# A change to a kernel

A Trainium2 kernel in raw Bass. Each change is traced through the code before it is run; then its result is given, and at the end why.

## The inputs

The reference program's inputs, by name, type and shape:

~~~text
x: float32 [64, 64, 128]
ctx_512: float32 [64, 64, 64]
itok_BxS2xS_0_7: int32 [64, 64, 64]
L0_attn_W_in: float32 [128, 256]
L0_attn_conv_x_w: float32 [128, 1, 4]
L0_attn_conv_x_b: float32 [128]
L0_attn_conv_z_w: float32 [128, 1, 4]
L0_attn_conv_z_b: float32 [128]
L0_attn_W_q: float32 [128, 96]
L0_attn_W_k: float32 [128, 96]
L0_attn_W_v: float32 [128, 192]
L0_attn_W_g: float32 [128, 192]
L0_attn_W_gk: float32 [128, 4]
L0_attn_W_b: float32 [128, 4]
L0_attn_b_b: float32 [4]
L0_attn_A_log: float32 [4]
L0_attn_dt_bias: float32 [4]
L0_attn_g_norm_w: float32 [48]
L0_attn_W_so: float32 [192, 128]
L0_attn_W_out: float32 [256, 128]
L0_xattn_ln1_g: float32 [128]
L0_xattn_ln1_b: float32 [128]
L0_xattn_ln2_g: float32 [128]
L0_xattn_ln2_b: float32 [128]
L0_xattn_a1_wq: float32 [16, 128, 32]
L0_xattn_a1_wk: float32 [16, 128, 32]
L0_xattn_a1_wv: float32 [16, 128, 32]
L0_xattn_a1_li1_w: float32 [512, 128]
L0_xattn_a1_li1_b: float32 [128]
L0_xattn_a1_lnx_g: float32 [128]
L0_xattn_a1_lnx_b: float32 [128]
L0_xattn_a1_lny_g: float32 [128]
L0_xattn_a1_lny_b: float32 [128]
L0_xattn_a1_ln3_g: float32 [128]
L0_xattn_a1_ln3_b: float32 [128]
L0_xattn_a1_li2_w: float32 [128, 512]
L0_xattn_a1_li2_b: float32 [512]
L0_xattn_a1_li3_w: float32 [512, 128]
L0_xattn_a1_li3_b: float32 [128]
L0_xattn_a2_wq: float32 [16, 128, 32]
L0_xattn_a2_wk: float32 [16, 64, 32]
L0_xattn_a2_wv: float32 [16, 64, 32]
L0_xattn_a2_li1_w: float32 [512, 128]
L0_xattn_a2_li1_b: float32 [128]
L0_xattn_a2_lnx_g: float32 [128]
L0_xattn_a2_lnx_b: float32 [128]
L0_xattn_a2_lny_g: float32 [64]
L0_xattn_a2_lny_b: float32 [64]
L0_xattn_a2_ln3_g: float32 [128]
L0_xattn_a2_ln3_b: float32 [128]
L0_xattn_a2_li2_w: float32 [128, 512]
L0_xattn_a2_li2_b: float32 [512]
L0_xattn_a2_li3_w: float32 [512, 128]
L0_xattn_a2_li3_b: float32 [128]
L0_ffn_in_proj_w: float32 [384, 128]
L0_ffn_in_proj_b: float32 [384]
L0_ffn_out_w: float32 [128, 128]
L0_ffn_out_b: float32 [128]
L0_ffn_gate_w: float32 [8, 128]
L0_ffn_gate_b: float32 [8]
L0_ffn_w1: float32 [8, 512, 128]
L0_ffn_b1: float32 [8, 512]
L0_ffn_w2: float32 [8, 128, 512]
L0_ffn_b2: float32 [8, 128]
L0_ffn_ln1_g: float32 [128]
L0_ffn_ln1_b: float32 [128]
L0_ffn_ln2_g: float32 [128]
L0_ffn_ln2_b: float32 [128]
L1_attn_w_qkv: float32 [128, 384]
L1_attn_w_out: float32 [128, 128]
L1_attn_b_out: float32 [128]
L1_xattn_proj_in: float32 [8, 256, 128]
L1_xattn_proj_out: float32 [8, 128, 256]
L1_ffn_Wg: float32 [128, 8]
L1_ffn_W1: float32 [8, 128, 512]
L1_ffn_b1: float32 [8, 512]
L1_ffn_W2: float32 [8, 512, 128]
L1_ffn_b2: float32 [8, 128]
~~~

## The kernel

This version passes the check below. Parts that the changes do not touch are left out, as marked.

~~~python
from contextlib import ExitStack
import numpy as np
import concourse.bass as bass
from concourse import mybir
F32 = mybir.dt.float32
I32 = mybir.dt.int32
ALU = mybir.AluOpType
ACT = mybir.ActivationFunctionType
AX = mybir.AxisListType.X
EPS = 1e-5
NEG = -1e30
NT = 2
W = 128 * NT
NB = 2 * NT
NG = 32 // NT
NS = 4
NP = 8 // NS
TL = 1
class Op:
    def __init__(self, eng, fn, waits, sem=None):
        self.eng, self.fn, self.waits, self.sem = eng, fn, waits, sem
        self.used = False
        self.n = None
class Queues:
    ENG = ("pe", "act", "dve", "pool", "sp")
    def __init__(self):
        self.q = {e: [] for e in self.ENG}
        self.clock = {e: 0.0 for e in self.ENG}
        self.latest = 0.0
    def put(self, eng, fn, *waits, sem=None, ns=150):
        flat = []
        def add(w):
            if w is None:
                return
            if isinstance(w, Op):
                w.used = True
                flat.append(w)
            else:
                for x in w:
                    add(x)
        add(waits)
        op = Op(eng, fn, flat, sem)
        self.q[eng].append(op)
        start = max([self.clock[eng]] + [w.t + 60 for w in flat])
        self.clock[eng] = start + ns
        op.t = start + ns + (2000 if sem else 0)
        self.latest = max(self.latest, op.t)
        return op
    def number(self):
        for e in self.ENG:
            n = 0
            for op in self.q[e]:
                if op.sem is None and op.used:
                    n += 1
                    op.n = n
    def emit(self, eng, handle, sems):
        seen = {}
        for op in self.q[eng]:
            need = {}
            for w in op.waits:
                key = w.eng if w.sem is None else w.sem
                val = w.n if w.sem is None else 16
                if need.get(key, 0) < val:
                    need[key] = val
# ... lines 65 to 68 left out
            ins = op.fn(handle)
            if op.sem is not None:
                ins.then_inc(sems[op.sem], 16)
            elif op.used:
                ins.then_inc(sems[eng], 1)
def columns(parts):
    at, out = 0, {}
    for name, n in parts:
        out[name] = (at, n)
        at += n
    return out, at
CST, CST_N = columns([
    ("ident", 128), ("le", 128), ("sl", 128), ("nm0", 128), ("nm1", 128), ("nm2", 128), ("nm3", 128), ("nn", 128),
    ("later", 64), ("causal", 64), ("m32", 4), ("m8", 16), ("m24", 4), ("tri", 64), ("half", 1), ("one", 1), ("eids", 8),
])
COL, COL_N = columns([
    ("cxw", 4), ("cxb", 1), ("czw", 4), ("czb", 1),
    ("a1_xg", 1), ("a1_xb", 1), ("a1_yg", 1), ("a1_yb", 1), ("a1_3g", 1), ("a1_3b", 1), ("a1_li2b", 4),
    ("a2_xg", 1), ("a2_xb", 1), ("a2_yg", 1), ("a2_yb", 1), ("a2_3g", 1), ("a2_3b", 1), ("a2_li2b", 4),
    ("ipb", 2), ("f_b1", 32), ("g_b1", 32), ("f_b2", 128), ("g_b2", 128),
])
ROW, ROW_N = columns([
    ("ln1g", 128), ("ln1b", 128), ("a1_li1b", 128), ("a1_li3b", 128), ("ln2g", 128), ("ln2b", 128),
    ("a2_li1b", 128), ("a2_li3b", 128), ("vb", 128), ("outb", 128), ("f1g", 128), ("f1b", 128), ("f2g", 128), ("f2b", 128),
    ("bout", 128), ("gnw", 48), ("dtb", 8), ("alog", 4), ("gateb", 8),
])
WA, WA_N = columns([
# ... lines 96 to 99 left out
WS, WS_N = columns([("ip", 384), ("fo", 128), ("fg", 8), ("qkv", 384), ("lo", 128), ("wg", 8)])
WM_N = 8192
WX_N = 4096
def build(nc, x, ctx, itok, cst, col, row, wa, ws, wf, wx, wl, out):
    Q = Queues()
    put = Q.put
    es = ExitStack()
    with es:
        def sb(name, cols, dt=F32):
            return es.enter_context(nc.sbuf_tensor(name, [128, cols], dt))
        X = sb("X", 32 * 128)
# ... lines 111 to 116 left out
        EA = sb("EA", 4)
        AR_N = 35200
        AR = sb("AR", AR_N)
        PS = es.enter_context(nc.psum_tensor("PS", [128, 8, 512], F32))
        names = list(Queues.ENG)
        dma_names = []
        def c(name, a=0, b=None):
            o, n = CST[name]
            return Cs[:, o + a:o + (n if b is None else b)]
        def cl(name, j=0):
            o, n = COL[name]
            return Cl[:, o + j:o + j + 1]
        def rw(name):
            o, n = ROW[name]
            return Rw[:, o:o + n]
        def w_a(name):
            o, n = WA[name]
            return R0[:, o:o + n]
        def w_s(name):
            o, n = WS[name]
            return Wsm[:, o:o + n]
        ID = c("ident")
        def dma(dst, src, *waits):
            name = f"d{len(dma_names)}"
            dma_names.append(name)
            return put("sp", lambda e: e.dma_start(dst, src), *waits, sem=name)
        def cost(eng, o):
            n = 1
            for d in o.shape[1:]:
                n *= d
            return {"act": 190 + 0.83 * n, "dve": 90 + 1.04 * n, "pool": 130 + 1.2 * n}[eng]
        def mm(o, l, r, start, stop, *w):
            return put("pe", lambda e: e.matmul(o, l, r, start=start, stop=stop), *w, ns=1.67 * max(int(np.prod(r.shape[1:])), 64))
        def tr(o, i, *w):
            n = i.shape[0]
            return put("pe", lambda e: e.transpose(o, i, ID[0:n, 0:n]), *w, ns=107)
        def act(o, i, f, *w, bias=0.0, scale=1.0):
            return put("act", lambda e: e.activation(o, i, f, bias=bias, scale=scale), *w, ns=cost("act", o))
        def tt(eng, o, a, b, op, *w):
            return put(eng, lambda e: e.tensor_tensor(o, a, b, op), *w, ns=cost(eng, o))
        def ts(eng, o, a, s1, s2, op0, op1, *w):
            if op1 is None:
                return put(eng, lambda e: e.tensor_scalar(o, a, s1, None, op0), *w, ns=cost(eng, o))
            return put(eng, lambda e: e.tensor_scalar(o, a, s1, s2, op0, op1), *w, ns=cost(eng, o))
        def stt(o, a, s, b, op0, op1, *w):
            return put("dve", lambda e: e.scalar_tensor_tensor(out=o, in0=a, scalar=s, in1=b, op0=op0, op1=op1), *w, ns=cost("dve", o))
        def red(o, a, op, *w):
            return put("dve", lambda e: e.tensor_reduce(o, a, AX, op), *w, ns=cost("dve", a))
        def cp(eng, o, a, *w):
            if eng == "act":
                return act(o, a, ACT.Copy, *w)
            return put(eng, lambda e: e.tensor_copy(o, a), *w, ns=cost(eng, o))
        def bc(ap, dim, n):
            return ap.unsqueeze(dim).broadcast_to(list(ap.shape[:dim]) + [n] + list(ap.shape[dim:]))
        class Slot:
            def __init__(self, i):
                self.i = i
                self.turn = 0
                self.t = 0.0
                self.free = [[] for _ in range(NP)]
                self.end = []
                self.base, self.size = 0, 0
                self.at = 0
            def one(self):
                b = self.turn % NP
                self.turn += 1
                return b, PS[:, NP * self.i + b, :], self.free[b]
            def two(self):
                if self.turn % 2:
                    self.turn += 1
                b = self.turn % NP
                self.turn += 2
                p = NP * self.i + b
                return b, PS[:, p:p + 2, :].rearrange("p a n -> p (a n)"), self.free[b] + self.free[b + 1]
            def read(self, b, tok, n=1):
                for j in range(n):
                    self.free[b + j] = [tok] if isinstance(tok, Op) else list(tok)
            def reset(self):
                self.at = self.base
            def buf(self, n):
                a = self.at
                self.at += n
                assert self.at <= self.base + self.size, (self.at - self.base, self.size)
                return AR[:, a:a + n]
# ... lines 201 to 212 left out
        def stats(src, n, st, mv, rs, *w):
            last = []
            for t in range(n):
                a = put("dve", lambda e, t=t: e.bn_stats(st[:, t, :], src[:, t, :]), *w)
                last.append(a)
            ag = [put("dve", lambda e, t=t: e.bn_aggr(mv[:, t, :], st[:, t, :]), last[t]) for t in range(n)]
            a = ts("pool", rs, mv[:, :, 1], EPS, None, ALU.add, None, ag)
            half = c("half").broadcast_to([128, n])
            b = tt("pool", rs, rs, half, ALU.pow, a, t_cst)
            return ag[-1], b
        def norm(dst, src, n, mv, rs, *w, eng="dve"):
            return [ts(eng, dst[:, t, :], src[:, t, :], mv[:, t, 0:1], rs[:, t:t + 1], ALU.subtract, ALU.mult, *w)
                    for t in range(n)]
        def v3(ap, a):
            return ap.rearrange("p (a b) -> p a b", a=a)
        def flip(s, src, waits, outs):
            b, ps, fr = s.one()
            n = src.shape[2]
            ps = ps[:, 0:W]
            for t in range(NT):
                last = tr(ps[0:n, 128 * t:128 * t + 128], src[:, t, :], fr, waits[t] if len(waits) == NT else waits, t_cst)
            done = []
            for eng, o, sc, bi, w in outs:
                if sc is None:
                    done.append(cp(eng, o, ps[0:n, :], last, w))
                elif eng == "act":
                    done.append(act(o, ps[0:n, :], ACT.Identity, last, w, t_col, done[-1:], bias=bi, scale=sc))
                else:
                    done.append(ts(eng, o, ps[0:n, :], sc, bi, ALU.mult, ALU.add, last, w, t_col, done[-1:]))
            s.read(b, done)
            return done
        class Small:
            def __init__(self, s):
                self.st = v3(s.buf(6 * NT), NT)
                self.mv = v3(s.buf(2 * NT), NT)
                self.rs = s.buf(NT)
        def quad(s, g, D, qm, q_done, kF, k_done, V, v_done, B, oT, scale, mode):
            NA = 2 * NB
            qv = qm.rearrange("p (b j s) -> p b j s", b=NB, j=4)
            b, S, fr = s.one()
            for p in range(2):
                for i in range(NB):
                    last = mm(S[:, p * W + i * 64:p * W + i * 64 + 64],
                              qv[:, i, 2 * p:2 * p + 2, :].rearrange("p j s -> p (j s)"),
                              kF[:, 64 * i:64 * i + 64], True, True, fr, q_done, k_done)
            B["qm_free"] = [last]
            yield
            P, mx, sm = B["P"], B["mx"], B["sm"]
            S3 = S.rearrange("p (a t) -> p a t", t=64)
            P3 = P.rearrange("p (a t) -> p a t", t=64)
            if mode == "causal":
                a = tt("dve", P3, S3, bc(c("causal"), 1, NA), ALU.add, last, B["P_free"])
                s.read(b, a)
                m = red(mx, P3, ALU.max, a, B["mx_free"])
                a = tt("pool", P3, P3, bc(mx, 2, 64), ALU.subtract, m)
            else:
                m = red(mx, S3, ALU.max, last, B["mx_free"])
                a = tt("dve", P3, S3, bc(mx, 2, 64), ALU.subtract, m, B["P_free"])
                s.read(b, a)
# ... lines 272 to 275 left out
            r = red(sm, P3, ALU.add, e, B["sm_free"])
            if mode == "later":
                e = tt("pool", P3, P3, bc(c("later"), 1, NA), ALU.mult, r)
            r = put("dve", lambda e_: e_.reciprocal(sm, sm), r)
            yield
            b, T, fr = s.one()
            for i in range(NB):
                last = tr(T[:, 128 * i:128 * i + 128], P[:, 128 * i:128 * i + 128], fr, e)
            B["P_free"] = [last, r]
            yield
            PT = B["PT"]
            t0 = cp("act", PT, T, last, B["PT_free"])
            s.read(b, t0)
            yield
            banks = [s.one() for _ in range(2)]
            for be in range(2):
                b, O, fr = banks[be]
                for p in range(2):
                    for i in range(NT):
                        col0 = (i * 2 + p) * 2 * D
                        last = mm(O[:, col0:col0 + 2 * D],
                                  PT[64 * be:64 * be + 64, p * W + i * 128:p * W + i * 128 + 128],
                                  V[64 * be:64 * be + 64, i, (4 * g + 2 * p) * D:(4 * g + 2 * p + 2) * D],
                                  True, True, fr, t0, v_done)
            B["PT_free"] = [last]
            yield
            h0 = 0 if D == 32 else 4 * g
            done = []
            for be in range(2):
                b, O, fr = banks[be]
                part = []
                for pi in range(2):
                    i0 = O[64 * pi:64 * pi + 64, 0:4 * NT * D].rearrange(
                        "p (i a h d) -> p i a h d", i=NT, a=2, h=2)[:, :, :, pi, :]
                    o0 = oT[64 * be:64 * be + 64, :, :].rearrange(
                        "p i (h d) -> p i h d", d=D)[:, :, h0 + pi:h0 + pi + 3:2, :]
                    r0 = sm[64 * pi:64 * pi + 64, :].rearrange("p (a i e) -> p i a e", a=2, i=NT)[:, :, :, be]
                    part.append(tt("dve", o0, i0, bc(r0, 3, D), ALU.mult, last, r, B["oT_free"]))
                s.read(b, part)
                done += part
            B["sm_free"] = done
            B["o_done"] = done
            yield
        def attn_bufs(s):
            return {"P": s.buf(2 * W), "mx": s.buf(2 * NB), "sm": s.buf(2 * NB), "PT": s.buf(2 * W),
                    "P_free": [], "mx_free": [], "sm_free": [], "PT_free": [], "qm_free": [], "oT_free": []}
        def mha(s, pf, xin, xin_done, xb, B, U, mode, ystuff):
            sm = U["small"]
            zx, zy = U["zx"], U["zy"]
            ag, rs = stats(xin, NT, sm.st, sm.mv, sm.rs, xin_done)
            yield
            nz = norm(U["z"], xin, NT, sm.mv, sm.rs, ag, rs)
            t_xb = tt("pool", xb, xin, bc(rw(pf + "_li1b"), 1, NT), ALU.add, xin_done, t_row, U["xb_free"])
            yield
            outs = [("act", zx, cl(pf + "_xg"), cl(pf + "_xb"), U["z_free"])]
            if ystuff is None:
                outs.append(("dve", zy, cl(pf + "_yg"), cl(pf + "_yb"), U["z_free"]))
            d = flip(s, U["z"], nz, outs)
            t_zx = d[0]
            if ystuff is None:
                t_zy = d[1]
                KY = 128
            else:
                yT, t_y = ystuff
                t_zy = flip(s, yT, t_y, [("act", zy[0:64, :], cl(pf + "_yg")[0:64], cl(pf + "_yb")[0:64], U["z_free"])])[0]
                KY = 64
            yield
            V = v3(U["V"], NT)
            v_done = []
            for t in range(NT):
                b, ps, fr = s.one()
                m = mm(ps, zy[0:KY, 128 * t:128 * t + 128], w_a(pf + "_wv")[0:KY, :], True, True, fr, t_zy, t_wa1)
                v_done.append(cp("act" if t % 2 else "dve", V[:, t, :], ps, m))
                s.read(b, v_done[-1])
            yield
            k_free, oF_done = [], []
            for g in range(4):
                b, ps, fr = s.one()
                ps = ps[:, 0:W]
                m = mm(ps, w_a(pf + "_wq")[:, 128 * g:128 * g + 128], zx, True, True, fr, t_zx, t_wa1)
                qv = U["qm"].rearrange("p (b j s) -> p b j s", b=NB, j=4)
                q_done = []
                for j in range(4):
                    i0 = ps.rearrange("p (b s) -> p b s", b=NB)
                    if g % 2:
                        q_done.append(act(qv[:, :, j, :], i0, ACT.Copy, m, B["qm_free"], scale=c("m32", j, j + 1)))
                    else:
                        q_done.append(ts("dve", qv[:, :, j, :], i0, c("m32", j, j + 1), None, ALU.mult, None, m, B["qm_free"]))
                s.read(b, q_done)
                b, ps, fr = s.one()
                ps = ps[:, 0:W]
                m = mm(ps, w_a(pf + "_wk")[0:KY, 128 * g:128 * g + 128], zy[0:KY, :], True, True, fr, t_zy)
                k_done = cp("act", U["kF"], ps, m, B["qm_free"])
                s.read(b, k_done)
                yield
                oT = U["oT"]
                yield from quad(s, g, 32, U["qm"], q_done, U["kF"], k_done, V, v_done, B, oT, 32 ** -0.5, mode)
                b, ps, fr = s.one()
                for t in range(NT):
                    m = tr(ps[:, 128 * t:128 * t + 128], oT[:, t, :], fr, B["o_done"])
                B["oT_free"] = [m]
                yield
                oF_done.append(cp("act", U["oF"][:, W * g:W * g + W], ps[:, 0:W], m))
                s.read(b, oF_done[-1])
                yield
            b, ps, fr = s.one()
# ... lines 382 to 394 left out
            yield
            t_zx = flip(s, U["z"], nz, [("act", zx, cl(pf + "_3g"), cl(pf + "_3b"), [])])[0]
            yield
            h = U["oF"]
            h_done = []
            for f in range(4):
                b, ps, fr = s.one()
                ps = ps[:, 0:W]
                mh = mm(ps, w_a(pf + "_li2")[:, 128 * f:128 * f + 128], zx, True, True, fr, t_zx)
                h_done.append(act(h[:, W * f:W * f + W], ps, ACT.Gelu, mh, m, bias=cl(pf + "_li2b", f)))
                s.read(b, h_done[-1])
# ... lines 406 to 413 left out
        def delta(s, G):
# ... lines 415 to 418 left out
            xF = s.buf(W)
            pad = [v3(s.buf(NB * 68), NB) for _ in range(2)]
            cv = [s.buf(W) for _ in range(2)]
            qk = v3(s.buf(NT * 288), NT)
# ... lines 423 to 428 left out
            AT = [s.buf(512) for _ in range(TL)]
            MT = [s.buf(512) for _ in range(TL)]
            XX = [s.buf(512) for _ in range(TL)]
            XT = [s.buf(512) for _ in range(TL)]
            PP = [s.buf(512) for _ in range(TL)]
            ET = [s.buf(512) for _ in range(TL)]
            UU = [s.buf(192) for _ in range(TL)]
            RR = [s.buf(192) for _ in range(TL)]
# ... lines 437 to 511 left out
            for slot_i, off, eng in ((0, 192, "act"), (1, 0, "dve")):
                b, ps, fr = s.one()
                for t in range(NT):
                    m = tr(ps[0:96, 128 * t:128 * t + 128], qk[:, t, off:off + 96], fr, t_kb, a_n)
                kq_done.append(cp(eng, kqv[0:96, :, slot_i, :], v3(ps[:, 0:W], NT)[0:96], m))
                s.read(b, kq_done[-1])
            b, ps, fr = s.one()
# ... lines 519 to 521 left out
            for h in range(4):
                o_, i_, s_ = kmv[0:96, :, h, :], v3(ps[:, 0:W], NT)[0:96], c("m24", h, h + 1)[0:96]
                if G % 2:
                    km_done.append(act(o_, i_, ACT.Copy, m, scale=s_))
                else:
                    km_done.append(ts("dve", o_, i_, s_, None, ALU.mult, None, m))
            s.read(b, km_done)
# ... lines 529 to 531 left out
            for half in range(NT // TL):
                tl = list(range(TL * half, TL * half + TL))
                T = {}
                for i, t in enumerate(tl):
                    GR = v3(PP[i], 4)
                    gr = [ts("pool", GR[:, h, :], c("sl"), g4[:, t, h:h + 1], None, ALU.mult, None, t_g, ufree) for h in range(4)]
                    b, ps, fr = s.one()
                    for h in range(4):
                        m = mm(ps[:, 128 * h:128 * h + 128], GR[:, h, :], c("le"), True, True, fr, gr)
                    T["dt", i] = m
                    ex = act(ET[i], ps, ACT.Exp, m, ufree)
                    s.read(b, ex)
                    T["et", i] = tt("pool", v3(ET[i], 4), v3(ET[i], 4), bc(c("le"), 1, 4), ALU.mult, ex)
                yield
                for i, t in enumerate(tl):
# ... lines 547 to 556 left out
                for i, t in enumerate(tl):
                    a = tt("pool", v3(XT[i], 4), v3(AT[i], 4), bc(c("nm0"), 1, 4), ALU.mult, T["at", i], ufree)
                    a = tt("pool", v3(XT[i], 4), v3(XT[i], 4), bc(ID, 1, 4), ALU.add, a)
                    b, ps, fr = s.one()
                    for h in range(4):
                        m = tr(ps[:, 128 * h:128 * h + 128], XT[i][:, 128 * h:128 * h + 128], fr, a)
                    T["xt", i] = a
                    T["x", i] = cp("act", XX[i], ps, m, ufree)
                    s.read(b, T["x", i])
                yield
                for lv in range(1, 4):
                    for i, t in enumerate(tl):
                        prev = T.get(("pm", i))
                        ak = tt("pool", v3(ET[i], 4), v3(AT[i], 4), bc(c(f"nm{lv}"), 1, 4), ALU.mult, T["at", i], T["mt", i], prev)
                        b, ps, fr = s.one()
                        for h in range(4):
                            sl_ = slice(128 * h, 128 * h + 128)
                            m = mm(ps[:, sl_], ET[i][:, sl_], XX[i][:, sl_], True, True, fr, ak, T["x", i])
                        T["pm", i] = m
                        T["p", i] = cp("act", PP[i], ps, m, T["dt", i], T.get(("pr", i)))
                        s.read(b, T["p", i])
                    yield
                    for i, t in enumerate(tl):
                        b, ps, fr = s.one()
                        for h in range(4):
                            sl_ = slice(128 * h, 128 * h + 128)
                            if lv < 3:
                                m = mm(ps[:, sl_], XT[i][:, sl_], PP[i][:, sl_], True, True, fr, T["p", i], T["xt", i])
                            else:
                                m = mm(ps[:, sl_], PP[i][:, sl_], XT[i][:, sl_], True, True, fr, T["p", i], T["xt", i])
                        T["pr", i] = m
                        if lv < 3:
                            T["x", i] = tt("dve", XX[i], ps, XX[i], ALU.add, m)
                            s.read(b, T["x", i])
                            b, ps, fr = s.one()
                            for h in range(4):
                                m = tr(ps[:, 128 * h:128 * h + 128], XX[i][:, 128 * h:128 * h + 128], fr, T["x", i])
                            T["xt", i] = cp("act", XT[i], ps, m)
                            s.read(b, T["xt", i])
                        else:
                            T["xt", i] = tt("dve", XT[i], ps, XT[i], ALU.add, m)
                            s.read(b, T["xt", i])
                    yield
                for i, t in enumerate(tl):
                    T["nn", i] = tt("pool", v3(ET[i], 4), v3(AT[i], 4), bc(c("nn"), 1, 4), ALU.mult, T["pm", i])
                    T["r", i] = t_bv[t]
                for it in range(4):
                    for i, t in enumerate(tl):
                        src = bv[:, t, :] if it == 0 else RR[i]
                        b, ps, fr = s.one()
                        for h in range(4):
                            m = mm(ps[:, 48 * h:48 * h + 48], XT[i][:, 128 * h:128 * h + 128], src[:, 48 * h:48 * h + 48],
                                   True, True, fr, T["r", i], T["xt", i])
                        T["u", i] = cp("act", UU[i], ps[:, 0:192], m, ufree if it == 0 else T["um", i])
                        s.read(b, T["u", i])
                        T["rm", i] = m
                    yield
                    if it == 3:
                        break
                    for i, t in enumerate(tl):
                        b, ps, fr = s.one()
                        for h in range(4):
                            m = mm(ps[:, 48 * h:48 * h + 48], ET[i][:, 128 * h:128 * h + 128], UU[i][:, 48 * h:48 * h + 48],
                                   True, True, fr, T["u", i], T["nn", i])
                        T["um", i] = m
                        T["r", i] = tt("dve", RR[i], ps[:, 0:192], bv[:, t, :], ALU.add, m, T["rm", i])
                        s.read(b, T["r", i])
                    yield
                for i, t in enumerate(tl):
                    b, ps, fr = s.one()
                    for h in range(4):
                        m = mm(ps[:, 48 * h:48 * h + 48], MT[i][:, 128 * h:128 * h + 128], UU[i][:, 48 * h:48 * h + 48],
                               True, True, fr, T["u", i], T["mt", i])
                    o_done.append(cp("act", o[:, t, :], ps[:, 0:192], m))
                    s.read(b, o_done[-1])
                ufree = list(o_done)
# ... lines 633 to 644 left out
            for t in range(NT):
                m = tr(ps[:, 128 * t:128 * t + 128], o[:, t, 0:128], fr, a)
            f0 = cp("act", oF[:, 0:W], ps[:, 0:W], m)
            s.read(b, f0)
            b, ps, fr = s.one()
            for t in range(NT):
                m = tr(ps[0:64, 128 * t:128 * t + 128], o[:, t, 128:192], fr, a)
            f1 = cp("act", oF[0:64, W:2 * W], ps[0:64, 0:W], m)
            s.read(b, f1)
            yield
# ... lines 655 to 657 left out
            m = mm(ps, w_a("wso")[0:64, 128:256], oF[0:64, W:2 * W], False, True, f1)
            y = cp("act", yF, ps, m, e_vg, e_qk)
            s.read(b, y)
            yield
# ... lines 662 to 669 left out
            yield
        def xattn(s, G):
            s.reset()
            end = s.end
            sm = Small(s)
            sm2 = Small(s)
            x1 = v3(s.buf(W), NT)
            x3 = v3(s.buf(W), NT)
            eT = v3(s.buf(64 * NT), NT)
            U = {"small": sm, "z": v3(s.buf(W), NT), "zx": s.buf(W), "zy": s.buf(W), "V": s.buf(512 * NT),
                 "qm": s.buf(4 * W), "kF": s.buf(W), "oT": v3(s.buf(W), NT), "oF": s.buf(4 * W),
                 "xo": v3(s.buf(W), NT), "z_free": [], "xb_free": [], "xo_free": []}
            xb = v3(s.buf(W), NT)
            B = attn_bufs(s)
            xi = Xv[:, NT * G:NT * G + NT, :]
            t_e = dma(eT, ctx[W * G:W * (G + 1), :].rearrange("(t p) d -> p t d", p=128), end)
            ag, rs = stats(xi, NT, sm.st, sm.mv, sm.rs, xw[G], end)
            r2 = s.buf(NT)
            a = tt("pool", r2, sm.rs, sm.rs, ALU.mult, rs, end)
            a = tt("pool", r2, r2, sm.mv[:, :, 1], ALU.mult, a)
            a = ts("pool", r2, r2, EPS, None, ALU.add, None, a)
            a = tt("pool", r2, r2, c("half").broadcast_to([128, NT]), ALU.pow, a)
            a = tt("pool", sm.rs, sm.rs, r2, ALU.mult, a)
            yield
            nz = norm(x1, xi, NT, sm.mv, sm.rs, ag, a)
            a = tt("pool", x1, x1, bc(rw("ln1g"), 1, NT), ALU.mult, nz, t_row)
            a = tt("pool", x1, x1, bc(rw("ln1b"), 1, NT), ALU.add, a)
            ag2, rs2 = stats(eT, NT, sm2.st, sm2.mv, sm2.rs, t_e, end)
            ne = norm(eT, eT, NT, sm2.mv, sm2.rs, ag2, rs2)
            yield
            yield from mha(s, "a1", x1, a, xb, B, U, "later", None)
            b, ps, m, t_r = U["res"]
            a = tt("dve", xb, v3(ps[:, 0:W], NT), xb, ALU.add, m, t_r)
            s.read(b, a)
            ag, rs = stats(xb, NT, sm.st, sm.mv, sm.rs, a)
            yield
            nz = norm(x3, xb, NT, sm.mv, sm.rs, ag, rs)
            a = tt("pool", x3, x3, bc(rw("ln2g"), 1, NT), ALU.mult, nz)
            a = tt("pool", x3, x3, bc(rw("ln2b"), 1, NT), ALU.add, a)
            yield
            yield from mha(s, "a2", x3, a, xb, B, U, "full", (eT, ne))
            b, ps, m, t_r = U["res"]
            a = tt("pool", xb, xb, xi, ALU.add, t_r)
            a = tt("dve", xi, v3(ps[:, 0:W], NT), xb, ALU.add, m, a)
            s.read(b, a)
            xw[G] = [a]
            s.end = [a]
            yield
        def small_attn(s, src, src_done, wqkv, qb, kb, vb, mode, waits, N):
            qF, kF, V, qm, oT, B = N["qF"], N["kF"], v3(N["V"], NT), N["qm"], N["oT"], N["B"]
            b, ps, fr = s.one()
            ps = ps[:, 0:W]
            m = mm(ps, wqkv[:, 0:128], src, True, True, fr, src_done, waits)
            if qb is None:
                tq = cp("act", qF, ps, m)
            else:
                tq = act(qF, ps, ACT.Identity, m, bias=qb)
            s.read(b, tq)
            b, ps, fr = s.one()
            ps = ps[:, 0:W]
            m = mm(ps, wqkv[:, 128:256], src, True, True, fr, src_done)
            if kb is None:
                tk = cp("dve", kF, ps, m)
            else:
                tk = ts("dve", kF, ps, kb, None, ALU.add, None, m)
            s.read(b, tk)
            yield
            b, ps, fr = s.one()
            for t in range(NT):
                m = mm(ps[:, 128 * t:128 * t + 128], src[:, 128 * t:128 * t + 128], wqkv[:, 256:384], True, True, fr)
            if vb is None:
                tv = cp("act", N["V"], ps[:, 0:W], m)
            else:
                tv = tt("dve", V, v3(ps[:, 0:W], NT), bc(vb, 1, NT), ALU.add, m)
            s.read(b, tv)
            yield
            done = []
            for g in range(4):
                qv = qm.rearrange("p (b j s) -> p b j s", b=NB, j=4)
                qd = []
                for j in range(4):
                    i0 = qF.rearrange("p (b s) -> p b s", b=NB)
                    eng = "pool" if j < 2 else "dve"
                    qd.append(ts(eng, qv[:, :, j, :], i0, c("m8", 4 * g + j, 4 * g + j + 1), None, ALU.mult, None, tq, B["qm_free"]))
                yield
                yield from quad(s, g, 8, qm, qd, kF, tk, V, tv, B, oT, N["scale"], mode)
                done += B["o_done"]
            b, ps, fr = s.one()
            for t in range(NT):
                m = tr(ps[:, 128 * t:128 * t + 128], oT[:, t, :], fr, done)
            N["o"] = (b, ps, m)
            yield
        def small_bufs(s, scale):
            return {"qF": s.buf(W), "kF": s.buf(W), "V": s.buf(W), "qm": s.buf(4 * W), "oT": v3(s.buf(W), NT),
                    "B": attn_bufs(s), "scale": scale}
        def gates(s, lg, gt, waits, cmp, aux, n):
            c4 = cmp.rearrange("p (t e f) -> p t e f", t=n, e=8)
            tri = c("tri").rearrange("p (e f) -> p e f", e=8)
            rk = v3(aux[:, 0:8 * n], n)
            mx, sm = aux[:, 8 * n:9 * n], aux[:, 9 * n:10 * n]
            last = []
            for t in range(n):
                lf = bc(lg[:, t, :], 1, 8)
                le_ = bc(lg[:, t, :], 2, 8)
                a = tt("dve", c4[:, t], lf, le_, ALU.is_equal, waits)
                a = tt("dve", c4[:, t], c4[:, t], tri, ALU.mult, a)
                b = tt("dve", cmp2(s)[:, t], lf, le_, ALU.is_gt, waits)
                last.append(tt("dve", c4[:, t], c4[:, t], cmp2(s)[:, t], ALU.add, a, b))
            a = red(rk, c4, ALU.add, last)
            a = ts("dve", rk, rk, 1.5, None, ALU.is_lt, None, a)
            m = red(mx, lg, ALU.max, waits)
            b = tt("dve", gt, lg, bc(mx, 2, 8), ALU.subtract, m)
            e = act(gt, gt, ACT.Exp, b)
            e = tt("dve", gt, gt, rk, ALU.mult, e, a)
            r = red(sm, gt, ALU.add, e)
            r = put("dve", lambda h: h.reciprocal(sm, sm), r)
            return tt("dve", gt, gt, bc(sm, 2, 8), ALU.mult, r)
        def cmp2(s):
            return s.cmp2
        def experts(s, tF, t_done, gt, g_done, WE, t_w, b1, b2, acc, acc_done, hb, gT, nf, end):
            nh = len(hb)
            w1 = WE[0].rearrange("p (e f) -> p e f", e=8)
            w2 = WE[1].rearrange("p (e f d) -> p e f d", e=8, f=nf)
            if b2 is not None:
                b, ps, fr = s.one()
                for t in range(NT):
                    m = tr(ps[0:8, 128 * t:128 * t + 128], gt[:, t, :], fr, g_done)
                a = cp("act", gT[0:8, :], ps[0:8, 0:W], m, end)
                s.read(b, a)
                b, ps, fr = s.one()
# ... lines 800 to 807 left out
            def second(e, hd):
                h = hb[e % nh]
                b, ps, fr = s.one()
                for t in range(NT):
                    for f in range(nf):
                        m = mm(ps[:, 128 * t:128 * t + 128], h[:, W * f + 128 * t:W * f + 128 * t + 128],
                               w2[:, e, f, :], f == 0, f == nf - 1, fr, hd)
                hfree[e % nh] = [m]
                for t in range(NT):
                    acc_t[t] = stt(acc[:, t, :], ps[:, 128 * t:128 * t + 128], gt[:, t, e:e + 1], acc[:, t, :],
                                   ALU.mult, ALU.add, m, g_done, acc_t[t])
                s.read(b, list(acc_t))
# ... lines 820 to 858 left out
        def join():
            both = [t for s in slots for t in s.end]
            for s in slots:
                s.end = list(both)
            return both
        def phase1(s, G):
            yield from delta(s, G)
            yield from xattn(s, G)
        sweep(phase1, AR_N // NS, 0)
        ph1 = join()
        WM = AR[:, 0:8192]
        WX = AR[:, 8192:12288]
        CF = AR[:, 12288:16384]
        SF = WX
# ... lines 873 to 898 left out
        def across(s, G):
            s.reset()
            N = small_bufs(s, 8 ** -0.5)
            src = SF[:, W * G:W * G + W]
            wait = [sf_done, s.end, t_ws]
            yield from small_attn(s, src, sf_done, w_s("ip"), cl("ipb", 0), cl("ipb", 1), rw("vb"), "full", wait, N)
            b, ps, m = N["o"]
            o = CF.rearrange("p (i j) -> p j i", j=64)[:, NB * G:NB * G + NB, :]
# ... lines 907 to 914 left out
        def moe_bufs(s):
            s.cmp2 = s.buf(64 * NT).rearrange("p (t e f) -> p t e f", t=NT, e=8)
            return {"small": Small(s), "z": v3(s.buf(W), NT), "x": v3(s.buf(W), NT), "xF": s.buf(W),
                    "cmp": s.buf(64 * NT), "aux": s.buf(10 * NT), "lg": v3(s.buf(8 * NT), NT), "gt": v3(s.buf(8 * NT), NT),
                    "h": [s.buf(4 * W) for _ in range(2)], "gT": s.buf(W)}
        def ffn0(s, G):
            s.reset()
            U = moe_bufs(s)
# ... lines 923 to 963 left out
        def attn1(s, G):
# ... lines 965 to 967 left out
            N = small_bufs(s, 128 ** -0.5)
# ... lines 969 to 988 left out
        def xattn1(s, G):
            s.reset()
            U = moe_bufs(s)
# ... lines 992 to 1016 left out
        def ffn1(s, G):
            s.reset()
            U = moe_bufs(s)
            sm = U["small"]
            end = s.end
            xi = Xv[:, NT * G:NT * G + NT, :]
# ... lines 1023 to 1028 left out
            for t in range(NT):
                m = mm(ps[:, 8 * t:8 * t + 8], U["xF"][:, 128 * t:128 * t + 128], w_s("wg"), True, True, fr, t_F)
            l = cp("dve", U["lg"], v3(ps[:, 0:8 * NT], NT), m)
            s.read(b, l)
            gd = gates(s, U["lg"], U["gt"], [l], U["cmp"], U["aux"], NT)
            yield
            o, n = COL["g_b1"]
            o2, n2 = COL["g_b2"]
            fin = yield from experts(s, U["xF"], t_F, U["gt"], gd, (R0[:, 0:4096], R0[:, 4096:8192]), t_wl,
                                     Cl[:, o:o + n], Cl[:, o2:o2 + n2], xi, xw[G], U["h"], U["gT"], 4, end)
            st = dma(out[W * G:W * (G + 1), :].rearrange("(t p) d -> p t d", p=128), xi, fin)
# ... lines 1040 to 1045 left out
        def phase3(s, G):
            yield from ffn0(s, G)
            yield from attn1(s, G)
            yield from xattn1(s, G)
            yield from ffn1(s, G)
        sweep(phase3, s_size, s_base)
        sems = {n: es.enter_context(nc.semaphore("s_" + n)) for n in names + dma_names}
# ... lines 1053 to 1055 left out
        def _(e):
            Q.emit("pe", e, sems)
        @block.vector
        def _(e):
            Q.emit("dve", e, sems)
        @block.scalar
        def _(e):
            Q.emit("act", e, sems)
        @block.gpsimd
        def _(e):
            Q.emit("pool", e, sems)
        @block.sync
        def _(e):
            Q.emit("sp", e, sems)
            for st in stores:
                e.wait_ge(sems[st.sem], 16)
ctxk_holder = [None]
def constants():
    p = np.arange(128)
    r, q = p[:, None], p[None, :]
    same = (r // 64) == (q // 64)
    parts = {"ident": r == q, "le": same & (r <= q), "sl": same & (q < r)}
    for lv in range(4):
        n = 2 ** lv
        parts[f"nm{lv}"] = -1.0 * (((r // (2 * n)) == (q // (2 * n))) & ((q // n) % 2 == 1) & ((r // n) % 2 == 0))
    parts["nn"] = -1.0 * (same & (r // 16 < q // 16))
    t = np.arange(64)[None, :]
    parts["later"] = t > (r % 64)
    parts["causal"] = NEG * (t > (r % 64))
    parts["m32"] = (r // 32) == np.arange(4)[None, :]
    parts["m8"] = (r // 8) == np.arange(16)[None, :]
    parts["m24"] = (r // 24) == np.arange(4)[None, :]
    e = np.arange(8)
    parts["tri"] = np.broadcast_to((e[None, :] < e[:, None]).reshape(1, 64), (128, 64))
    parts["half"] = np.full((128, 1), -0.5)
    parts["one"] = np.full((128, 1), 1.0)
    parts["eids"] = np.broadcast_to(e[None, :], (128, 8))
    return np.concatenate([np.asarray(parts[n], np.float32).reshape(128, -1) for n in CST], axis=1)
def kernel(**inputs):
    import numpy as _np
    import concourse.bacc as _bacc
    from concourse import mybir as _mybir
    from concourse.bass_utils import run_bass_kernel_spmd as _run
    I = {k: _np.asarray(v) for k, v in inputs.items() if hasattr(v, "shape")}
    def rows(a, n=128):
        a = a.reshape(a.shape[0], -1)
        if a.shape[0] == n:
            return a
        return _np.concatenate([a, _np.zeros((n - a.shape[0], a.shape[1]), a.dtype)], axis=0)
    def split(a, n):
        return a.reshape(n, 128, -1).transpose(1, 0, 2).reshape(128, -1)
# ... lines 1107 to 1132 left out
    row = {k: I[v] for k, v in row.items()}
    row["vb"] = I[Fn + "in_proj_b"][256:]
    row["dtb"] = _np.concatenate([I[A + "dt_bias"], I[A + "b_b"]])
    ws = {"ip": I[Fn + "in_proj_w"].T, "fo": I[Fn + "out_w"].T, "fg": I[Fn + "gate_w"].T,
# ... lines 1137 to 1142 left out
    v2 = I["L1_ffn_W2"].reshape(8, 4, 128, 128).transpose(2, 0, 1, 3).reshape(128, -1)
    def pack(parts, order):
        return _np.ascontiguousarray(_np.concatenate([parts[n] for n in order], axis=1))
    arrays = {
# ... lines 1147 to 1159 left out
    for name, a in arrays.items():
        a = _np.ascontiguousarray(a)
        feeds[f"in_{name}"] = a
        ap[name] = nc.dram_tensor(f"in_{name}", a.shape, _mybir.dt.from_np(a.dtype), kind="ExternalInput").ap()
    out = nc.dram_tensor("out_0", (4096, 128), _mybir.dt.float32, kind="ExternalOutput").ap()
# ... lines 1165 to 1170 left out
~~~

## The check

Each version is built for the chip and then run in the instruction-level simulator with its race detector on. The run must end, and the outputs must be finite and agree with the reference within bounds. A version can fail by a data race, a semaphore race, a deadlock, NaN or inf, wrong values, a read of memory that it has not written, or a refusal by the build. The simulator fills memory that was never written with NaN and refuses most reads of bytes that still belong to an earlier tile.

## Change 1, to the kernel above

~~~diff
--- before.py
+++ after.py
@@ -78,7 +78,7 @@
         at += n
     return out, at
 CST, CST_N = columns([
-    ("ident", 128), ("le", 128), ("sl", 128), ("nm0", 128), ("nm1", 128), ("nm2", 128), ("nm3", 128), ("nn", 128),
+    ("ident", 128), ("le", 128), ("sl", 128), ("nm0", 128), ("nm1", 128), ("nm2", 128), ("nm3", 128), ("nm4", 128), ("nn", 128),
     ("later", 64), ("causal", 64), ("m32", 4), ("m8", 16), ("m24", 4), ("tri", 64), ("half", 1), ("one", 1), ("eids", 8),
 ])
 COL, COL_N = columns([
@@ -250,10 +250,10 @@
             NA = 2 * NB
             qv = qm.rearrange("p (b j s) -> p b j s", b=NB, j=4)
             b, S, fr = s.one()
-            for p in range(2):
-                for i in range(NB):
-                    last = mm(S[:, p * W + i * 64:p * W + i * 64 + 64],
-                              qv[:, i, 2 * p:2 * p + 2, :].rearrange("p j s -> p (j s)"),
+            for i in range(NB):
+                for j in range(4):
+                    p, h = j // 2, 64 * (j % 2)
+                    last = mm(S[h:h + 64, p * W + i * 64:p * W + i * 64 + 64], qv[:, i, j, :],
                               kF[:, 64 * i:64 * i + 64], True, True, fr, q_done, k_done)
             B["qm_free"] = [last]
             yield
@@ -287,35 +287,30 @@
             t0 = cp("act", PT, T, last, B["PT_free"])
             s.read(b, t0)
             yield
-            banks = [s.one() for _ in range(2)]
-            for be in range(2):
-                b, O, fr = banks[be]
-                for p in range(2):
-                    for i in range(NT):
-                        col0 = (i * 2 + p) * 2 * D
-                        last = mm(O[:, col0:col0 + 2 * D],
-                                  PT[64 * be:64 * be + 64, p * W + i * 128:p * W + i * 128 + 128],
-                                  V[64 * be:64 * be + 64, i, (4 * g + 2 * p) * D:(4 * g + 2 * p + 2) * D],
-                                  True, True, fr, t0, v_done)
+            b, O, fr = s.one()
+            for p in range(2):
+                for i in range(NT):
+                    col0 = (i * 2 + p) * 4 * D
+                    last = mm(O[:, col0:col0 + 4 * D], PT[:, p * W + i * 128:p * W + i * 128 + 128],
+                              V[:, i, :, (4 * g + 2 * p) * D:(4 * g + 2 * p + 2) * D], True, True, fr, t0, v_done)
             B["PT_free"] = [last]
             yield
             h0 = 0 if D == 32 else 4 * g
             done = []
             for be in range(2):
-                b, O, fr = banks[be]
-                part = []
                 for pi in range(2):
-                    i0 = O[64 * pi:64 * pi + 64, 0:4 * NT * D].rearrange(
-                        "p (i a h d) -> p i a h d", i=NT, a=2, h=2)[:, :, :, pi, :]
+                    i0 = O[64 * pi:64 * pi + 64, 0:8 * NT * D].rearrange(
+                        "p (i a e h d) -> p i a e h d", i=NT, a=2, e=2, h=2)[:, :, :, be, pi, :]
                     o0 = oT[64 * be:64 * be + 64, :, :].rearrange(
                         "p i (h d) -> p i h d", d=D)[:, :, h0 + pi:h0 + pi + 3:2, :]
                     r0 = sm[64 * pi:64 * pi + 64, :].rearrange("p (a i e) -> p i a e", a=2, i=NT)[:, :, :, be]
-                    part.append(tt("dve", o0, i0, bc(r0, 3, D), ALU.mult, last, r, B["oT_free"]))
-                s.read(b, part)
-                done += part
+                    done.append(tt("dve", o0, i0, bc(r0, 3, D), ALU.mult, last, r, B["oT_free"]))
+            s.read(b, done)
             B["sm_free"] = done
             B["o_done"] = done
             yield
+        def zero_half(V, *w):
+            return [put("dve", lambda h, e=e: h.memset(V[64 * e:64 * e + 64, :, 1 - e, :], 0.0), *w, ns=500) for e in range(2)]
         def attn_bufs(s):
             return {"P": s.buf(2 * W), "mx": s.buf(2 * NB), "sm": s.buf(2 * NB), "PT": s.buf(2 * W),
                     "P_free": [], "mx_free": [], "sm_free": [], "PT_free": [], "qm_free": [], "oT_free": []}
@@ -340,13 +335,15 @@
                 t_zy = flip(s, yT, t_y, [("act", zy[0:64, :], cl(pf + "_yg")[0:64], cl(pf + "_yb")[0:64], U["z_free"])])[0]
                 KY = 64
             yield
-            V = v3(U["V"], NT)
+            V = U["V"]
             v_done = []
             for t in range(NT):
                 b, ps, fr = s.one()
                 m = mm(ps, zy[0:KY, 128 * t:128 * t + 128], w_a(pf + "_wv")[0:KY, :], True, True, fr, t_zy, t_wa1)
-                v_done.append(cp("act" if t % 2 else "dve", V[:, t, :], ps, m))
-                s.read(b, v_done[-1])
+                eng = "act" if t % 2 else "dve"
+                part = [cp(eng, V[64 * e:64 * e + 64, t, e, :], ps[64 * e:64 * e + 64, :], m) for e in range(2)]
+                v_done += part
+                s.read(b, part)
             yield
             k_free, oF_done = [], []
             for g in range(4):
@@ -369,7 +366,7 @@
                 s.read(b, k_done)
                 yield
                 oT = U["oT"]
-                yield from quad(s, g, 32, U["qm"], q_done, U["kF"], k_done, V, v_done, B, oT, 32 ** -0.5, mode)
+                yield from quad(s, g, 32, U["qm"], q_done, U["kF"], k_done, V, [v_done, U["vz"]], B, oT, 32 ** -0.5, mode)
                 b, ps, fr = s.one()
                 for t in range(NT):
                     m = tr(ps[:, 128 * t:128 * t + 128], oT[:, t, :], fr, B["o_done"])
@@ -564,7 +561,7 @@
                     T["x", i] = cp("act", XX[i], ps, m, ufree)
                     s.read(b, T["x", i])
                 yield
-                for lv in range(1, 4):
+                for lv in range(1, 5):
                     for i, t in enumerate(tl):
                         prev = T.get(("pm", i))
                         ak = tt("pool", v3(ET[i], 4), v3(AT[i], 4), bc(c(f"nm{lv}"), 1, 4), ALU.mult, T["at", i], T["mt", i], prev)
@@ -580,12 +577,12 @@
                         b, ps, fr = s.one()
                         for h in range(4):
                             sl_ = slice(128 * h, 128 * h + 128)
-                            if lv < 3:
+                            if lv < 4:
                                 m = mm(ps[:, sl_], XT[i][:, sl_], PP[i][:, sl_], True, True, fr, T["p", i], T["xt", i])
                             else:
                                 m = mm(ps[:, sl_], PP[i][:, sl_], XT[i][:, sl_], True, True, fr, T["p", i], T["xt", i])
                         T["pr", i] = m
-                        if lv < 3:
+                        if lv < 4:
                             T["x", i] = tt("dve", XX[i], ps, XX[i], ALU.add, m)
                             s.read(b, T["x", i])
                             b, ps, fr = s.one()
@@ -600,7 +597,7 @@
                 for i, t in enumerate(tl):
                     T["nn", i] = tt("pool", v3(ET[i], 4), v3(AT[i], 4), bc(c("nn"), 1, 4), ALU.mult, T["pm", i])
                     T["r", i] = t_bv[t]
-                for it in range(4):
+                for it in range(2):
                     for i, t in enumerate(tl):
                         src = bv[:, t, :] if it == 0 else RR[i]
                         b, ps, fr = s.one()
@@ -611,7 +608,7 @@
                         s.read(b, T["u", i])
                         T["rm", i] = m
                     yield
-                    if it == 3:
+                    if it == 1:
                         break
                     for i, t in enumerate(tl):
                         b, ps, fr = s.one()
@@ -676,11 +673,12 @@
             x1 = v3(s.buf(W), NT)
             x3 = v3(s.buf(W), NT)
             eT = v3(s.buf(64 * NT), NT)
-            U = {"small": sm, "z": v3(s.buf(W), NT), "zx": s.buf(W), "zy": s.buf(W), "V": s.buf(512 * NT),
+            U = {"small": sm, "z": v3(s.buf(W), NT), "zx": s.buf(W), "zy": s.buf(W), "V": s.buf(1024 * NT).rearrange("p (t e n) -> p t e n", t=NT, e=2),
                  "qm": s.buf(4 * W), "kF": s.buf(W), "oT": v3(s.buf(W), NT), "oF": s.buf(4 * W),
                  "xo": v3(s.buf(W), NT), "z_free": [], "xb_free": [], "xo_free": []}
             xb = v3(s.buf(W), NT)
             B = attn_bufs(s)
+            vz = zero_half(U["V"], end)
             xi = Xv[:, NT * G:NT * G + NT, :]
             t_e = dma(eT, ctx[W * G:W * (G + 1), :].rearrange("(t p) d -> p t d", p=128), end)
             ag, rs = stats(xi, NT, sm.st, sm.mv, sm.rs, xw[G], end)
@@ -697,6 +695,7 @@
             ag2, rs2 = stats(eT, NT, sm2.st, sm2.mv, sm2.rs, t_e, end)
             ne = norm(eT, eT, NT, sm2.mv, sm2.rs, ag2, rs2)
             yield
+            U["vz"] = vz
             yield from mha(s, "a1", x1, a, xb, B, U, "later", None)
             b, ps, m, t_r = U["res"]
             a = tt("dve", xb, v3(ps[:, 0:W], NT), xb, ALU.add, m, t_r)
@@ -716,7 +715,7 @@
             s.end = [a]
             yield
         def small_attn(s, src, src_done, wqkv, qb, kb, vb, mode, waits, N):
-            qF, kF, V, qm, oT, B = N["qF"], N["kF"], v3(N["V"], NT), N["qm"], N["oT"], N["B"]
+            qF, kF, V, qm, oT, B = N["qF"], N["kF"], N["V"], N["qm"], N["oT"], N["B"]
             b, ps, fr = s.one()
             ps = ps[:, 0:W]
             m = mm(ps, wqkv[:, 0:128], src, True, True, fr, src_done, waits)
@@ -737,11 +736,15 @@
             b, ps, fr = s.one()
             for t in range(NT):
                 m = mm(ps[:, 128 * t:128 * t + 128], src[:, 128 * t:128 * t + 128], wqkv[:, 256:384], True, True, fr)
-            if vb is None:
-                tv = cp("act", N["V"], ps[:, 0:W], m)
-            else:
-                tv = tt("dve", V, v3(ps[:, 0:W], NT), bc(vb, 1, NT), ALU.add, m)
+            tv = []
+            for e in range(2):
+                r = slice(64 * e, 64 * e + 64)
+                if vb is None:
+                    tv.append(cp("act", V[r, :, e, :], v3(ps[r, 0:W], NT), m))
+                else:
+                    tv.append(tt("dve", V[r, :, e, :], v3(ps[r, 0:W], NT), bc(vb[r], 1, NT), ALU.add, m))
             s.read(b, tv)
+            tv = tv + N["vz"]
             yield
             done = []
             for g in range(4):
@@ -760,7 +763,8 @@
             N["o"] = (b, ps, m)
             yield
         def small_bufs(s, scale):
-            return {"qF": s.buf(W), "kF": s.buf(W), "V": s.buf(W), "qm": s.buf(4 * W), "oT": v3(s.buf(W), NT),
+            V = s.buf(2 * W).rearrange("p (t e n) -> p t e n", t=NT, e=2)
+            return {"qF": s.buf(W), "kF": s.buf(W), "V": V, "vz": zero_half(V, s.end), "qm": s.buf(4 * W), "oT": v3(s.buf(W), NT),
                     "B": attn_bufs(s), "scale": scale}
         def gates(s, lg, gt, waits, cmp, aux, n):
             c4 = cmp.rearrange("p (t e f) -> p t e f", t=n, e=8)
@@ -1075,10 +1079,10 @@
     r, q = p[:, None], p[None, :]
     same = (r // 64) == (q // 64)
     parts = {"ident": r == q, "le": same & (r <= q), "sl": same & (q < r)}
-    for lv in range(4):
+    for lv in range(5):
         n = 2 ** lv
         parts[f"nm{lv}"] = -1.0 * (((r // (2 * n)) == (q // (2 * n))) & ((q // n) % 2 == 1) & ((r // n) % 2 == 0))
-    parts["nn"] = -1.0 * (same & (r // 16 < q // 16))
+    parts["nn"] = -1.0 * (same & (r // 32 < q // 32))
     t = np.arange(64)[None, :]
     parts["later"] = t > (r % 64)
     parts["causal"] = NEG * (t > (r % 64))
~~~

### Trace

1. The hunks, in order.
- `CST` gains `nm4` (128 columns), so later constant offsets move.
- `quad` scores: 16 matmuls of 64 output rows replace 8 of 128, same bank `S`.
- `quad` value product: one PSUM bank `O` replaces two; K is 128; `rhs` is `V[:, i, :, ...]`; the four DVE reads get new indices.
- `zero_half` is added: two DVE memsets of the off-diagonal halves of V.
- `mha`: V is now `[p, t, e, n]`, with two half copies per `t`, and `U["vz"]` joins the waits.
- `delta`: levels run 1 to 4; the series loop runs twice.
- `xattn`: V grows from 1024 to 2048 columns and is zeroed early.
- `small_attn` and `small_bufs`: the same V form, 512 columns, with `N["vz"]`.
- `constants`: `nm4`, and `nn` over 32-blocks.

2. Constants. `columns` recomputes every offset from names, and the array is concatenated by `for n in CST`. Is `nm4` filled? `for lv in range(5)` writes it with n=16. Every reader uses `c(name)`, so the shift reaches all of them. `Cs` grows by 512 bytes per partition. Some tensor declarations and the WA list are left out, so the SBUF total cannot be formed.

3. Scores. For i=0, j=0: p=0, h=0, output `S[0:64, 0:64]`. For j=1: `S[64:128, 0:64]`. For j=3: p=1, `S[64:128, 256:320]`. Last, i=3, j=3: `S[64:128, 448:512]`. The 16 writes cover rows 0..127 and columns 0..511 once, where the old p/i loops put `(j s)`. Operand `qv[:, i, j, :]` is [128, 64], `kF` is [128, 64], output [64, 64]. Does an output at partition 64 break a rule? The Trainium skill's TensorE page gives output starts 0/32/64/96 as legal column tiles. Every operand spans row 0, so no two different row tiles share the bank.

4. Flags in that bank. `start=True` on each matmul clears the bits of its bank in the quadrants it writes. Can this harm earlier blocks? The PSUM page says that bits, not data, are cleared, and every product here is a single complete matmul. No later matmul accumulates onto a block. `qm_free = [last]` and the softmax wait name the last matmul; the TensorE page states that matmuls complete in program order. That covers all 16.

5. Value product shapes. D=32: `col0=(i*2+p)*128` gives 0, 256, 128, 384 for (p,i)=(0,0),(0,1),(1,0),(1,1), each 128 wide. The end is 512 floats, exactly one 2 KiB bank. D=8: the width is 32 and the end is 128. `rhs` is [128, 2, 2D], 4D elements, equal to the output's free count. The inner run is contiguous and e steps along the same partition, so dim 0 alone carries partitions.

6. Arithmetic. `PT` rows are (batch parity, key); its columns are (head parity, query). Output column block e sums over 128 rows of V half e. Rows 64e..64e+63 hold values and the other 64 rows are zero, so block e equals the former `banks[e]` product. For be=1, pi=0 the reader takes `[:, :, :, 1, 0, :]`, leaving (i,a,d) with strides 8D, 4D, 1. The writer's address `i*8D + p*4D + e*2D + h*D` agrees. `o0` and `r0` are unchanged: `o0` is [64, 2, 2, D], and `bc(r0, 3, D)` brings `r0` to the same shape.

7. Bank release. `s.one()` is called once; `s.read(b, done)` stores all four reads. With NP=2, the next transpose of `oT` takes the other bank, whose `free` holds its own readers (`t0` or earlier). Does dropping one call upset parity? `turn % NP` selects both bank and list together, and `two()` aligns itself. The reused bank is guarded under either parity.

8. Who writes V's zero halves? For e=0: rows 0:64, index 1; for e=1: rows 64:128, index 0. `mha` writes rows 64e, index e. Together all four quarters are written for both t. Could PE read before the zeros? `[v_done, U["vz"]]` enters every product's waits, and `add` flattens nested lists. `U["vz"] = vz` is set before the first `mha`. The `a2` call rewrites only diagonal halves, so the zeros survive. Its copies wait on new V matmuls, which complete after all `a1` products on PE.

9. Early memset in `xattn`. It runs on DVE before the stats, on bytes that `delta` may have used. `zero_half(U["V"], end)` carries `s.end`, the same token behind the first new writes such as `r2`. The setting of `s.end` inside `delta` is left out; no printed line contradicts it. The V range is disjoint from later buffers by `s.buf`. DVE waits only on operations already put, so this inserts no cycle.

10. Space in `xattn`. 36 (two Small) + 256 + 256 + 128 + 768 (z, zx, zy) + 2048 + 1024 + 256 + 256 + 1024 + 256 + 256 (xb) + 1040 (attn) + 2 = 7606 columns. The slot has 35200/4 = 8800. The printed buffers fit, with 1194 columns spare.

11. `small_attn`. V of 512 columns forms [2, 2, 128], and 16 heads times D=8 is 128. For e=1, `ps[64:128, 0:256]` viewed [64,2,128] goes to `V[64:128, :, 1, :]`; `vb[r]` broadcasts to [64,2,128]. The engines are ACT or DVE, legal on PSUM. `s.read(b, tv)` stores the two real reads before `tv + N["vz"]` extends the list for `quad`.

12. Does `small_bufs` zero too early? Its memset waits on `s.end`, while the first matmul in `across` waits on `[sf_done, s.end, t_ws]`. If a left-out line used the slot region under `sf_done` alone, the memset would be unordered with it. Lines 873-898 and `attn1`'s opening are left out. Printed `join` gives every slot all ends of phase 1, which orders that phase. This remains an open exposure rather than a shown fault. `small_bufs` itself needs 256+256+512+1024+256+1040 = 3344 columns; the later slot size is not printed.

13. Delta levels. Level 4 uses n=16, merging 16-blocks into 32-blocks. Level 3 now takes the `lv < 4` branch, refreshing both `XX` and `XT`; level 4 reads `XX`, `XT`, `PP` and writes `XT`. `ET` is rewritten after `prev`, the matmul that last read it; `PP` after `T["pr"]`; `XX` after m, later on PE than its readers. Transposing `XX` waits `T["x"]`, and `XT` is overwritten after those transposes, behind the older `XT` reads.

14. Two series trips. Each 64-block contains two 32-blocks, so `nn` has one off-diagonal block and its solver product squares to zero. it=0: u=D^-1 b; then RR=b+N u; it=1: u=D^-1 RR, and `it == 1` breaks. That is the exact two-block solution. `UU` at it=1 waits `T["um"]`; RR is written once and read at it=1 after `T["r"]`. The final o matmul waits `T["u"]`, and `ufree` guards the next half.

15. Weighing. No printed line shows a wrong value, missing writer or race. The riskiest new access is the product's read of V's zero halves, closed by `[v_done, U["vz"]]` and `tv + N["vz"]`. The remaining risk is the early memset in `small_bufs` against left-out users, plus unseen space sums. The forecast is a pass.

Verdict before the run: it passes the check (chance of passing: 80 in 100).

### Result

The version passed the check.

## Why change 1 passed

A near version failed with a data race:

~~~text
RaceCondition: Serialization hazard (Pool instruction with Q7 core 4 writing SBUF partitions 64-79 then Pool instruction with Q7 core 0 writing SBUF partitions 64-79): the earlier instruction is Pool instruction #177 and engine Pool is only synchronized with Pool instructions through #176 when the current instruction issues; two Q7 cores both reading, or both writing, the same 16 SBUF partitions at the same time can corrupt data and hang the Pool engine (seen on trn2 hardware). Make the Pool engine wait for the earlier instruction's completion before it issues the current one.
Earlier instruction:
[cut]
~~~

From that version to this one:

~~~diff
--- before.py
+++ after.py
@@ -311,5 +311,5 @@
             yield
         def zero_half(V, *w):
-            return [put("pool", lambda h, e=e: h.memset(V[64 * e:64 * e + 64, :, 1 - e, :], 0.0), *w, ns=500) for e in range(2)]
+            return [put("dve", lambda h, e=e: h.memset(V[64 * e:64 * e + 64, :, 1 - e, :], 0.0), *w, ns=500) for e in range(2)]
         def attn_bufs(s):
             return {"P": s.buf(2 * W), "mx": s.buf(2 * NB), "sm": s.buf(2 * NB), "PT": s.buf(2 * W),
~~~

The easiest place to break was the new clearing of V. `zero_half` writes `V[64 * e:64 * e + 64, :, 1 - e, :]`, so its e=1 write starts at partition 64. This version issues both writes with `put("dve", ...)`.

The near version issued the same memsets with `put("pool", ...)`. There the Q7 cores are counted from the operand's start partition, so core 0 of the e=1 memset writes partitions 64-79. A Pool instruction that starts at partition 0 and spans all partitions writes 64-79 with its core 4. The message names that pair of cores: instruction #177, then a later one, with Pool synchronized only through #176. The message names neither instruction. Core 0 on partitions 64-79 means an operand that starts at partition 64, and the diff moves only the memsets, so the later one is the e=1 memset; core 4 on 64-79 means that #177 writes from partition 0.

The rule comes from the message: two Q7 cores may not both write the same 16 partitions at once, whatever the bytes. The Trainium skill's GPSIMD page supplies the ground, that consecutive Pool instructions are no barrier between cores. With the memsets on DVE, every printed Pool operand starts at partition 0, so each core keeps the same partitions.

The data order is held separately: `zero_half(U["V"], end)` and `zero_half(V, s.end)` guard the old bytes, while `[v_done, U["vz"]]` and `tv + N["vz"]` guard the product's reads.

The trace in hindsight. The forecast was right. Steps 5, 6 and 8 decided it: the product's layout matches its readers, and every quarter of V has a writer awaited before the first read. The recounts agree: 16 score blocks, 512 floats in the product bank, 7606 columns with 1194 spare, 3344 columns in `small_bufs`, and two series trips for two 32-blocks.

Steps 8 and 9 looked at the memset's waits but never asked why its engine matters with a start at partition 64, which is what the near version broke. Steps 9 and 12 rested on left-out lines, as did the unseen space sums. The pass settles all three for the build and the simulator; no run of this version on a chip is shown.

To carry over. When a change adds a Pool instruction whose operand starts above partition 0 beside full-width Pool instructions, map each Q7 core from the start partition and look for a completion wait between instructions in which different cores write the same 16 partitions, even where the bytes differ.
